# A change to a kernel

A Trainium2 kernel in raw Bass. Each change is traced through the code before it is run; then its result is given, and at the end why.

## The inputs

From the reference program:

~~~python
kernel_name = 'mk_flamingo_gated_d2_seqx_r4_34f6e3'
~~~

The reference program's inputs, by name, type and shape:

~~~text
x: float32 [4, 512, 512]
ctx_2048: float32 [4, 512, 512]
mask_BxSxS2_ff0: float32 [4, 512, 512]
g_xattn: float32 [2]
g_ffn: float32 [2]
L0_xattn_wq: float32 [512, 512]
L0_xattn_bq: float32 [512]
L0_xattn_wk: float32 [512, 512]
L0_xattn_bk: float32 [512]
L0_xattn_wv: float32 [512, 512]
L0_xattn_bv: float32 [512]
L0_xattn_wo: float32 [512, 512]
L0_xattn_bo: float32 [512]
L0_ffn_gate_up_packed: int32 [2816, 64]
L0_ffn_gate_up_scales: float16 [4, 2816]
L0_ffn_down_packed: int32 [512, 176]
L0_ffn_down_scales: float16 [11, 512]
L1_xattn_wq: float32 [512, 2048]
L1_xattn_wk: float32 [512, 512]
L1_xattn_wv: float32 [512, 512]
L1_xattn_wo: float32 [2048, 512]
L1_xattn_wk_ctx: float32 [512, 512]
L1_xattn_wv_ctx: float32 [512, 512]
L1_xattn_q_norm_w: float32 [128]
L1_xattn_k_norm_w: float32 [128]
L1_ffn_router_w: float32 [64, 512]
L1_ffn_w_gate: float32 [64, 512, 192]
L1_ffn_w_up: float32 [64, 512, 192]
L1_ffn_w_down: float32 [64, 192, 512]
~~~

## The kernel

This version passes the check below. Parts that the changes do not touch are left out, as marked.

~~~python
from contextlib import ExitStack
import numpy as np
import concourse.bass as bass
from concourse import mybir
ALU = mybir.AluOpType
ACT = mybir.ActivationFunctionType
AX = mybir.AxisListType
F32 = mybir.dt.float32
F32R = mybir.dt.float32r
BF16 = mybir.dt.bfloat16
F16 = mybir.dt.float16
I32 = mybir.dt.int32
U32 = mybir.dt.uint32
P = 128
B = 4
# ... lines 16 to 18 left out
NT = S // P
T = B * S
TILES = T // P
# ... lines 22 to 39 left out
def clear_all(eng, sems):
    numbers = sorted(sem.num for sem in sems)
    while numbers:
        first = numbers[0]
        run = [n for i, n in enumerate(numbers) if n == first + i]
        eng.sem_clear(range(first, first + len(run)))
# ... lines 46 to 83 left out
def mm3(pe, out, lhsT, rhs, first, last, **kw):
    (lh, ll), (rh, rl) = lhsT, rhs
    pe.matmul(out, ll, rh, start=first, stop=False, **kw)
# ... lines 87 to 91 left out
def layer_norm(dve, step, var_ready, rstd_ready, turn, x, m, xn):
# ... lines 93 to 95 left out
    dve.wait_ge(rstd_ready, turn + 1)
    step(dve.tensor_scalar(xn, x, m["mv"][:, 0:1], m["rstd"][:], ALU.subtract, ALU.mult))
def norm_buffers(st):
    return {"stats": st.sb("stats", [P, 6], F32), "mv": st.sb("mv", [P, 2], F32),
            "ve": st.sb("ve", [P, 1], F32), "rstd": st.sb("rstd", [P, 1], F32)}
def quantise(dve, step, x, m, out):
    step(dve.tensor_reduce(m["amax"][:], x, AX.X, ALU.max, apply_absolute_value=True))
    step(dve.tensor_scalar(m["s"][:], m["amax"][:], float(np.float32(1 / 127)), 1e-8, ALU.mult, ALU.max))
    step(dve.reciprocal(m["sinv"][:], m["s"][:]))
    step(dve.tensor_scalar(m["scaled"][:], x, m["sinv"][:], 127.0, ALU.mult, ALU.min))
    step(dve.tensor_scalar(m["scaled"][:], m["scaled"][:], -127.0, ROUND, ALU.max, ALU.add))
    return dve.tensor_scalar(out, m["scaled"][:], ROUND, None, ALU.subtract)
def constants(st, nc):
    c = {"ident": st.sb("ident", [P, P], F32), "identb": st.sb("identb", [P, P], BF16),
         "ones": st.sb("ones", [P, P], F32), "mhalf": st.sb("mhalf", [P, 1], F32)}
    return c
def make_constants(pool, c, made):
    pool.memset(c["ident"][:], 0.0).then_inc(made, 1)
    pool.memset(c["ones"][:], 1.0).then_inc(made, 1)
    pool.memset(c["mhalf"][:], -0.5).then_inc(made, 1)
    pool.wait_ge(made, 3)
    pool.affine_select(out=c["ident"][:], in_=c["ident"][:], compare_op=ALU.not_equal, fill=1.0, base=0,
                       pattern=[[-1, P]], channel_multiplier=1).then_inc(made, 1)
    pool.wait_ge(made, 4)
    pool.tensor_copy(c["identb"][:], c["ident"][:]).then_inc(made, 1)
CONSTS = 5
GROUPS0 = TILES * 4
JOBS_OF_NEXT = {1: [("K", 0)], 2: [("K", 1)], 3: [("K", 2)], 4: [("K", 3)], 5: [("X", 0)], 6: [("X", 1)], 7: [("X", 2)],
                8: [("X", 3), ("S", 0)], 9: [("Q", 0)], 10: [("Q", 1)], 11: [("Q", 2)], 12: [("Q", 3), ("V", 0)],
# ... lines 125 to 131 stand in the diff
    if G >= 6 and (G - 6) % 4 == 0 and (G - 6) // 4 < TILES:
        jobs.append(("t", (G - 6) // 4, 0))
    if G >= 7 and (G - 7) % 4 == 0 and (G - 7) // 4 < TILES:
        jobs.append(("p", (G - 7) // 4, 0))
    return jobs
# ... lines 137 to 146 stand in the diff
        bank[job] = at
        before[job] = last.get(at)
        rank[job] = (by, count[by] + 1)
        count[by] += 1
        last[at] = job
    return {job: n + 1 for n, job in enumerate(jobs)}, bank, rank, before
def layer0_attention(nc, d, x_out):
    with ExitStack() as ctx:
        st = Stage(nc, ctx, "a0")
        sb, ps, sem = st.sb, st.ps, st.sem
        c = constants(st, nc)
        gate = sb("gate", [P, 1], F32)
        wqT = sb("wqT", [P, KC, D], BF16)
        woT = sb("woT", [P, KC, D], BF16)
        swq = sb("swq", [P, KC], F32)
        bqs = sb("bqs", [P, KC], F32)
        bk = sb("bk", [P, KC], F32)
        swo_row = sb("swo_row", [P, D], F32)
        bv_row = sb("bv_row", [P, D], F32)
        bo_row = sb("bo_row", [P, D], F32)
        wk = [sb(f"wk{i}", [P, KC, D], F32R) for i in range(2)]
        wv = [sb(f"wv{i}", [P, KC, D], F32R) for i in range(2)]
        bank = [ps(f"bank{i}", [P, 512], F32) for i in range(8)]
        prepare_layer0_weights(nc, d, c, gate, wqT, woT, swq, bqs, bk, swo_row, bv_row, bo_row, wk, wv, bank)
        x4 = sb("x4", [P, 3, NT, D], F32)
        ctx_f = sb("ctx_f", [P, KC, S], F32)
        ctx_s = [sb(f"ctx_s{i}", [P, KC, S], F32R) for i in range(2)]
# ... lines 174 to 200 left out
                 "sx_out q_raw q_made scored shifted expd turned ev_act ev_dve weighed oT_out backed o_part o_scaled o_round "
                 "o_quant gbo_made x_biased y_made added step_dve")
        s = {n: sem(n) for n in names.split()}
        x_loaded = [sem(f"x_loaded{i}") for i in range(3)]
        mask_loaded = [sem(f"mask_loaded{i}") for i in range(2)]
        stored = [sem(f"stored{i}") for i in range(3)]
        number, job_bank, rank, before = job_tables()
        free = {"act": s["free_act"], "dve": s["free_dve"]}
        x_src = d["x"].rearrange("b (t p) n -> b p t n", p=P)
        mask_src = d["mask"].rearrange("b (t p) n -> (b t) p n", p=P)
        ctxT_src = d["ctxT"].rearrange("b (k p) s -> b p k s", p=P)
        x_dst = x_out.rearrange("(g p) n -> g p n", p=P)
        with nc.Block() as block:
            @block.sync
            def _(sp):
                def load(b):
                    if b:
                        sp.wait_ge(s["c_lo"], KC * b)
                    sp.dma_start(ctx_f[:], ctxT_src[b]).then_inc(s["c_loaded"], 16)
                    if b >= 3:
                        sp.wait_ge(stored[b % 3], 16 * NT)
                    sp.dma_start(x4[:, b % 3], x_src[b]).then_inc(x_loaded[b % 3], 16)
                def load_mask(t):
                    sp.dma_start(mask[:, t % 2], mask_src[t]).then_inc(mask_loaded[t % 2], 16)
                def store(t):
                    sp.wait_ge(s["added"], t + 1)
                    sp.dma_start(x_dst[t], x4[:, t // NT % 3, t % NT]).then_inc(stored[t // NT % 3], 16)
# ... lines 228 to 239 stand in the diff
                for i in range(3):
                    sp.wait_ge(stored[i], 16 * NT * len(range(i, B, 3)))
            @block.gpsimd
            def _(pool):
                pool.memset(mhalf4[:], -0.5).then_inc(s["mhalf_made"], 1)
                def context_lo(b):
                    for i in range(KC):
                        pool.wait_ge(s["c_hi"], KC * b + i + 1)
                        pool.tensor_tensor(ctx_s[1][:, i], ctx_f[:, i], ctx_s[0][:, i].bitcast(F32), ALU.subtract).then_inc(s["c_lo"], 1)
                def normalise(b):
                    pool.wait_ge(s["stat_ready"], b + 1)
                    pool.tensor_tensor(rstd[:], ve[:], mhalf4[:], ALU.pow).then_inc(s["rstd_ready"], 1)
                    pool.wait_ge(s["rstd_ready"], b + 1)
                    for t in range(NT):
                        pool.tensor_scalar(xn[:, t], x4[:, b % 3, t], negm[:, t:t + 1], rstd[:, t:t + 1],
                                           ALU.add, ALU.mult).then_inc(s["normed"], 1)
                def quantise_x(b):
                    pool.wait_ge(s["x_scaled"], b + 1)
                    for t in range(NT):
                        pool.tensor_scalar(xn[:, t], xn[:, t], xinv[:, t:t + 1], ROUND, ALU.mult, ALU.add).then_inc(s["x_round"], 1)
                        pool.tensor_scalar(diag[:, t], c["ident"][:], xs[:, t:t + 1], 1.0, ALU.mult, ALU.mult).then_inc(s["diagonal"], 1)
                        pool.wait_ge(s["x_round"], NT * b + t + 1)
                        pool.tensor_scalar(qx[:, t], xn[:, t], -ROUND, 1.0, ALU.add, ALU.mult).then_inc(s["x_quant"], 1)
                def bias_x(t):
                    xt = x4[:, t // NT % 3, t % NT]
                    pool.tensor_tensor(xt, xt, bo_row[:], ALU.add).then_inc(s["x_biased"], 1)
                def quantise_o(t):
                    u = t % 2
                    pool.wait_ge(s["o_scaled"], t + 1)
                    if t:
                        pool.wait_ge(s["job_done"], number[("t", t - 1, 0)])
                    pool.tensor_scalar(rounded[:], o[:, u], oinv[:, u:u + 1], ROUND, ALU.mult, ALU.add).then_inc(s["o_round"], 1)
                    pool.wait_ge(s["o_round"], t + 1)
                    pool.tensor_scalar(qo[:], rounded[:], -ROUND, 1.0, ALU.add, ALU.mult).then_inc(s["o_quant"], 1)
                def add(t):
                    xt = x4[:, t // NT % 3, t % NT]
                    pool.wait_ge(s["x_biased"], t + 1)
                    pool.wait_ge(s["y_made"], t + 1)
                    pool.tensor_tensor(xt, xt, y[:], ALU.add).then_inc(s["added"], 1)
                pool.tensor_scalar(bo_row[:], bo_row[:], gate[:], 1.0, ALU.mult, ALU.mult).then_inc(s["gbo_made"], 1)
                pool.wait_ge(s["gbo_made"], 1)
                context_lo(0)
                normalise(0)
                quantise_x(0)
                for G in range(GROUPS0 + DRAIN0):
                    g, b = G % 16, G // 16
                    if G >= 5 and (G - 5) % 4 == 0 and (G - 5) // 4 < TILES:
                        quantise_o((G - 5) // 4)
                    if b + 1 < B:
                        if g == 0:
                            context_lo(b + 1)
                        if g == 1:
                            normalise(b + 1)
                        if g == 4:
# ... lines 294 to 301 stand in the diff
                    if b:
                        act.wait_ge(s["job_done"], number[("V", b - 1, 3)])
                    act.wait_ge(s["c_loaded"], 16 * (b + 1))
                    for i in range(KC):
                        act.activation(ctx_s[0][:, i], ctx_f[:, i], ACT.Copy).then_inc(s["c_hi"], 1)
                def evict(job):
                    kind, b, i = job
                    if kind not in "KXt":
                        return
                    src = bank[job_bank[job]]
                    act.wait_ge(s["job_done"], number[job])
                    if kind == "K":
                        act.activation(k[:, b % 2, i], src[:], ACT.Identity, bias=bk[:, i:i + 1]).then_inc(s["free_act"], 1)
                    elif kind == "X":
                        act.activation(qxT[:, :, i * P:i * P + P],
                                       src[:, :].bitcast(BF16)[:, 0:D].rearrange("p (k n) -> p k n", k=KC),
                                       ACT.Copy).then_inc(s["free_act"], 1)
                    else:
                        act.activation(qoT[:].rearrange("p k n -> p (k n)"), src[:, :].bitcast(BF16)[:, 0:D],
                                       ACT.Copy).then_inc(s["free_act"], 1)
                def make_q(job):
                    kind, b, i = job
                    if kind == "Q":
                        act.wait_ge(s["q_raw"], KC * b + i + 1)
                        act.activation(q[:, b % 2, i], qraw[:, i % 2], ACT.Identity, scale=swq[:, i:i + 1],
                                       bias=bqs[:, i:i + 1]).then_inc(s["q_made"], 1)
                def exp(n):
                    if n >= 4 * GROUPS0:
                        return
                    T, h = n // H0, n % H0
                    act.wait_ge(s["shifted"], n + 1)
# ... lines 333 to 339 stand in the diff
                        act.wait_ge(s["weighed"], (n - RING0) // 4 + 1)
                    act.activation(probT[:, n % RING0], turn_ps[n % 2][:], ACT.Copy).then_inc(s["ev_act"], 1)
                def copy_out(G):
                    if 0 <= G < GROUPS0:
                        act.wait_ge(s["weighed"], G + 1)
                        if G >= 2:
                            act.wait_ge(s["backed"], G - 1)
                        act.activation(oT[:, G % 2], o_ps[:, 0:P], ACT.Copy).then_inc(s["oT_out"], 1)
                context_hi(0)
                for job in JOBS_OF_FIRST:
# ... lines 350 to 367 stand in the diff
            @block.tensor
            def _(pe):
                def do(job):
                    kind, b, i = job
                    to = bank[job_bank[job]]
                    if before[job]:
                        by, nth = rank[before[job]]
                        pe.wait_ge(free[by], nth)
                    if kind in "KV":
                        if i == 0:
                            pe.wait_ge(s["c_lo"], KC * b + KC)
                        for a in range(KC):
                            if kind == "K":
                                mm = mm3(pe, to[:], [w[:, a, i * P:i * P + P] for w in wk], [x[:, a] for x in ctx_s],
                                         a == 0, a == KC - 1)
                            else:
                                mm = mm3(pe, to[:], [x[:, a, i * P:i * P + P] for x in ctx_s], [w[:, a] for w in wv],
                                         a == 0, a == KC - 1)
                    elif kind == "X":
                        pe.wait_ge(s["x_quant"], NT * b + i + 1)
                        for a in range(KC):
                            mm = pe.transpose(to[:, :].bitcast(BF16)[:, a * P:a * P + P], qx[:, i, a * P:a * P + P], c["identb"][:])
                    elif kind == "S":
                        pe.wait_ge(s["diagonal"], NT * b + NT)
                        mm = pe.matmul(to[:], c["ones"][:], diag[:].rearrange("p t n -> p (t n)"), start=True, stop=True)
                    elif kind == "Q":
                        if i == 0:
# ... lines 395 to 406 left out
                def scores(G):
                    if G >= GROUPS0:
                        return
                    T, j = G // 4, G % 4
                    b = T // NT
                    u = b % 2
                    if G % 16 == 0:
                        pe.wait_ge(s["q_made"], KC * b + KC)
                        by, nth = rank[("K", b, 3)]
                        pe.wait_ge(free[by], nth)
                    if G == 0:
                        by, nth = rank[("V", 0, 3)]
                        pe.wait_ge(free[by], nth)
                    if G:
                        pe.wait_ge(s["shifted"], 4 * G)
                    for i in range(4):
                        pe.matmul(bank[i][:], q[32 * i:32 * i + 32, u, j, T % NT * P:T % NT * P + P],
                                  k[32 * i:32 * i + 32, u, j], start=True, stop=True).then_inc(s["scored"], 1)
                def turn(n):
                    if n >= 4 * GROUPS0:
                        return
                    G, i = n // 4, n % 4
                    pe.wait_ge(s["expd"], n + 1)
                    if i >= 2:
                        pe.wait_ge((s["ev_act"], s["ev_dve"])[i % 2], 2 * G + 1)
                    elif G:
                        pe.wait_ge((s["ev_act"], s["ev_dve"])[i % 2], 2 * G)
                    for a in range(4):
                        mm = pe.transpose(turn_ps[n % 2][:, a * P:a * P + P], prob[:, n % RING0, a * P:a * P + P], c["ident"][:])
                    mm.then_inc(s["turned"], 1)
                def weigh(G):
                    if not 0 <= G < GROUPS0:
                        return
                    b, j = G // 16, G % 4
                    if G % 16 == 0:
                        by, nth = rank[("V", b, 3)]
                        pe.wait_ge(free[by], nth)
                    pe.wait_ge(s["ev_act"], 2 * G + 2)
                    pe.wait_ge(s["ev_dve"], 2 * G + 2)
                    if G:
                        pe.wait_ge(s["o_part"], G)
                    for a in range(4):
                        for i in range(4):
                            h = 4 * j + i
                            mm = pe.matmul(o_ps[32 * i:32 * i + 32, 0:P], v[:, b % 2, a, h * D0:h * D0 + D0],
                                           probT[:, (4 * G + i) % RING0, a * P:a * P + P], start=(a == 0), stop=(a == 3))
                    mm.then_inc(s["weighed"], 1)
                def back(G):
                    if 0 <= G < GROUPS0:
                        pe.wait_ge(s["oT_out"], G + 1)
                        pe.transpose(o_ps[:, P:2 * P], oT[:, G % 2], c["ident"][:]).then_inc(s["backed"], 1)
                for job in JOBS_OF_FIRST:
                    do((job[0], 0, job[1]))
                scores(0)
# ... lines 461 to 474 stand in the diff
                step = Chain(dve, s["step_dve"])
                def statistics(b, t0, t1):
                    if t0 == 0:
                        dve.wait_ge(x_loaded[b % 3], 16 * (b // 3 + 1))
                        if b:
                            dve.wait_ge(s["normed"], NT * b)
                    for t in range(t0, t1):
                        step(dve.bn_stats(stats[:, t], x4[:, b % 3, t]))
                        step(dve.bn_aggr(mv[:, t], stats[:, t]))
                    if t1 == NT:
                        dve.tensor_scalar(negm[:], mv[:, :, 0:1].rearrange("p t a -> p (t a)"), -1.0, None, ALU.mult)
                        dve.tensor_scalar(ve[:], mv[:, :, 1:2].rearrange("p t a -> p (t a)"), LN_EPS, None, ALU.add).then_inc(s["stat_ready"], 1)
                def scale_x(b, t0, t1):
                    if t0 == 0 and b:
                        dve.wait_ge(s["x_quant"], NT * b)
                    for t in range(t0, t1):
                        dve.wait_ge(s["normed"], NT * b + t + 1)
                        step(dve.tensor_reduce(xmax[:, t:t + 1], xn[:, t], AX.X, ALU.max, apply_absolute_value=True))
                    if t1 == NT:
                        step(dve.tensor_scalar(xs[:], xmax[:], float(np.float32(1 / 127)), 1e-8, ALU.mult, ALU.max))
                        dve.reciprocal(xinv[:], xs[:]).then_inc(s["x_scaled"], 1)
                def evict(job):
                    kind, b, i = job
                    if kind in "KXt":
                        return
                    src = bank[job_bank[job]]
                    dve.wait_ge(s["job_done"], number[job])
                    if kind == "S":
                        dve.tensor_copy(sx_row[:], src[:]).then_inc(s["free_dve"], 1)
                    elif kind == "Q":
                        if i == 0:
                            by, nth = rank[("S", b, 0)]
                            dve.wait_ge(s["free_dve"], nth)
                        if KC * b + i >= 2:
                            dve.wait_ge(s["q_made"], KC * b + i - 1)
                        dve.tensor_tensor(qraw[:, i % 2], src[:], sx_row[:], ALU.mult).then_inc(s["free_dve"], 1)
                        dve.wait_ge(s["free_dve"], rank[job][1])
                        dve.sem_inc(s["q_raw"], 1)
                    elif kind == "V":
                        dve.tensor_tensor(v[:, b % 2, i], src[:], bv_row[:], ALU.add).then_inc(s["free_dve"], 1)
                    else:
                        if b:
                            dve.wait_ge(s["added"], b)
                        dve.scalar_tensor_tensor(y[:], src[:], osg[:, b % 2:b % 2 + 1], swo_row[:], ALU.mult, ALU.mult).then_inc(s["free_dve"], 1)
                        dve.wait_ge(s["free_dve"], rank[job][1])
                        dve.sem_inc(s["y_made"], 1)
                def shift(n):
                    if n >= 4 * GROUPS0:
                        return
                    T = n // H0
                    if n % H0 == 0:
                        dve.wait_ge(mask_loaded[T % 2], 16 * (T // 2 + 1))
                    dve.wait_ge(s["scored"], n + 1)
                    if n >= RING0:
                        dve.wait_ge(s["turned"], n - RING0 + 1)
                    dve.tensor_tensor_reduce(prob[:, n % RING0], bank[n % 4][:], mask[:, T % 2], -1.0, 3.0e38, ALU.add, ALU.min,
                                             nmax[:, n % RING0:n % RING0 + 1]).then_inc(s["shifted"], 1)
                def copy_turned(n):
                    if not 0 <= n < 4 * GROUPS0:
                        return
                    dve.wait_ge(s["turned"], n + 1)
                    if n >= RING0:
                        dve.wait_ge(s["weighed"], (n - RING0) // 4 + 1)
                    dve.tensor_copy(probT[:, n % RING0], turn_ps[n % 2][:]).then_inc(s["ev_dve"], 1)
                def scale_out(G):
                    if not 0 <= G < GROUPS0:
                        return
                    T, j = G // 4, G % 4
                    u = T % 2
                    dve.wait_ge(s["expd"], 4 * G + 4)
                    step(dve.reciprocal(rinv[:, G % 2], rsum[:, u, 4 * j:4 * j + 4]))
                    dve.wait_ge(s["backed"], G + 1)
                    if j == 0 and T >= 2:
                        dve.wait_ge(s["o_round"], T - 1)
                    dve.tensor_tensor(o[:, u, j * P:j * P + P].rearrange("p (h e) -> p h e", h=4),
                                      o_ps[:, P:2 * P].rearrange("p (h e) -> p h e", h=4),
                                      rinv[:, G % 2].rearrange("p (h e) -> p h e", e=1).to_broadcast([P, 4, D0]),
                                      ALU.mult).then_inc(s["o_part"], 1)
                    if j == 3:
                        dve.wait_ge(s["o_part"], G + 1)
                        if T >= 2:
                            dve.wait_ge(s["o_round"], T - 1)
                        step(dve.tensor_reduce(omax[:, u:u + 1], o[:, u], AX.X, ALU.max, apply_absolute_value=True))
                        step(dve.tensor_scalar(os[:, u:u + 1], omax[:, u:u + 1], float(np.float32(1 / 127)), 1e-8, ALU.mult, ALU.max))
                        step(dve.tensor_scalar(osg[:, u:u + 1], os[:, u:u + 1], gate[:], None, ALU.mult))
                        dve.reciprocal(oinv[:, u:u + 1], os[:, u:u + 1]).then_inc(s["o_scaled"], 1)
                dve.wait_ge(s["mhalf_made"], 1)
                statistics(0, 0, NT)
                scale_x(0, 0, NT)
                for job in JOBS_OF_FIRST:
# ... lines 565 to 580 stand in the diff
                            statistics(b + 1, 2 * g, 2 * g + 2)
                        if g in (3, 4):
                            scale_x(b + 1, 2 * (g - 3), 2 * (g - 3) + 2)
        st.clear()
def prepare_layer0_weights(nc, d, c, gate, wqT, woT, swq, bqs, bk, swo_row, bv_row, bo_row, wk, wv, bank):
    with ExitStack() as ctx:
        st = Stage(nc, ctx, "w0")
        sb, sem = st.sb, st.sem
        nat = [sb(f"nat{i}", [P, KC, D], F32) for i in range(2)]
        full = [sb(f"full{i}", [P, KC, D], F32) for i in range(2)]
        q_int = [sb(f"q_int{i}", [P, KC, D], BF16) for i in range(2)]
        tmp = sb("tmp", [P, KC, D], F32)
        bq = sb("bq", [P, KC], F32)
        amax, scale, inv = (sb(n, [P, 2, KC], F32) for n in ("amax", "scale", "inv"))
        diag = sb("diag", [P, KC, P], F32)
        loaded, made, rounded, turned, copied, spread, spread_out, split_hi, split_lo, step_dve, gated = (
            sem(n) for n in "loaded made rounded turned copied spread spread_out split_hi split_lo step_dve gated".split())
        LOADS = 9
        with nc.Block() as block:
            @block.sync
            def _(sp):
                for to, of in ((nat[0], "L0_wq"), (nat[1], "L0_wo"), (full[0], "L0_wkT"), (full[1], "L0_wvT")):
                    sp.dma_start(to[:], d[of].rearrange("(k p) n -> p k n", p=P)).then_inc(loaded, 16)
                sp.dma_start(bq[:], d["L0_bq"].rearrange("(p k) -> p k", p=P)).then_inc(loaded, 16)
                sp.dma_start(bk[:], d["L0_bk"].rearrange("(p k) -> p k", p=P)).then_inc(loaded, 16)
                sp.dma_start(bv_row[:], row_of(d["L0_bv"], 0, D)).then_inc(loaded, 16)
                sp.dma_start(bo_row[:], row_of(d["L0_bo"], 0, D)).then_inc(loaded, 16)
                sp.dma_start(gate[:], row_of(d["g_xattn"], 0, 1)).then_inc(loaded, 16)
# ... lines 609 to 633 left out
            def _(dve):
# ... lines 635 to 650 left out
                for w, to in enumerate((wqT, woT)):
# ... lines 652 to 658 left out
                for i, w in enumerate((wk, wv)):
# ... lines 660 to 667 left out
def dequantise_fp4(nc, d, gu, dn):
    with ExitStack() as ctx:
# ... lines 670 to 682 left out
        shift = sb("shift", [P, 1], I32)
# ... lines 684 to 686 left out
        with nc.Block() as block:
            @block.sync
            def _(sp):
                sp.dma_start(shift[:], d["shifts"]).then_inc(shift_loaded, 16)
                for n, (src, r, col, ssrc, g, w, _to) in enumerate(work):
# ... lines 692 to 701 left out
            def _(act):
                for n, (*_, w, to) in enumerate(work):
# ... lines 704 to 706 left out
            def _(dve):
# ... lines 708 to 713 left out
                for n, (*_, w, to) in enumerate(work):
                    dve.wait_ge(loaded[n % 2], 32 * (n // 2 + 1))
                    wd = words[n % 2][:, 0:w]
                    step(dve.tensor_scalar(code[:, 0:w], wd, shift[:], 7, ALU.logical_shift_right, ALU.bitwise_and))
                    step(dve.tensor_scalar(sign[:, 0:w], wd, shift[:], 8, ALU.logical_shift_right, ALU.bitwise_and))
# ... lines 719 to 735 left out
def layer0_ffn(nc, d, x_in, x_out):
    with ExitStack() as ctx:
# ... lines 738 to 768 left out
        ROUNDS = TILES // SUB // 2
        with nc.Block() as block:
# ... lines 771 to 830 left out
            def _(pe):
                pe.wait_ge(consts_made, CONSTS)
                with pe.Fori(0, ROUNDS) as n:
                    def turn(u):
                        for t in range(SUB):
                            pe.wait_ge(normed, u * SUB + t + 1)
                            for k in range(KC):
                                mm = pe.transpose(xT_ps[t][:, k * P:k * P + P], xn[:, t, k * P:k * P + P], c["ident"][:])
                            mm.then_inc(x_turned, 1)
# ... lines 840 to 863 left out
                    turn(0)
                    up(0)
                    turn(1)
# ... lines 867 to 904 left out
                    def add(u):
                        for t in range(SUB):
                            k = u * SUB + t
                            dve.wait_ge(squared, k + 1)
                            dve.tensor_scalar(ms[:], ss[:], 1.0 / D, RMS_EPS, ALU.mult, ALU.add).then_inc(ms_ready, 1)
                            dve.wait_ge(rms_ready, k + 1)
                            step(dve.tensor_tensor(rg[:], rr[:], gate[:], ALU.mult))
                            step(dve.scalar_tensor_tensor(x[u][:, t], y_ps[t][:], rg[:], x[u][:, t], ALU.mult, ALU.add))
                            dve.sem_inc(y_used, 1)
                        dve.sem_inc(x_ready, 1)
# ... lines 915 to 940 left out
def layer1_projections(nc, d, x_in, scr):
    with ExitStack() as ctx:
# ... lines 943 to 979 left out
        ITEMS = TILES * TURNED
# ... lines 981 to 990 left out
        with nc.Block() as block:
            @block.sync
            def _(sp):
                def load(g):
                    u = g % 2
                    if g >= 2:
                        sp.wait_ge(s["normed"], g - 1)
                        sp.wait_ge(s["c_lo"], g - 1)
                    sp.dma_start(x[:, u], x_src[g]).then_inc(x_loaded[u], 16)
                    sp.dma_start(cx[:, u], ctxT_src[g // NT, g % NT]).then_inc(c_loaded[u], 16)
# ... lines 1001 to 1007 left out
                def store_turned(n):
                    b, t, j = n // TURNED // NT, n // TURNED % NT, n % TURNED
                    slot = n % RING_T
                    for i, ready in enumerate((s["t_hi"], s["t_lo"])):
# ... lines 1012 to 1019 left out
                def store_v(n):
                    b, t = n // 2 // NT, n // 2 % NT
                    blk = t + NT if n % 2 == 0 else t
                    for i, ready in enumerate((s["v_hi"], s["v_lo"])):
                        sp.wait_ge(ready, n + 1)
                        sp.dma_start(scr["v"][i][b][:, blk], vs[i][:, n % 2].bitcast(F32)).then_inc(v_stored[n % 2], 16)
                load(0)
                load_weight(0)
                load_weight(1)
                for i, n in enumerate(("L1_q_norm", "L1_k_norm")):
# ... lines 1030 to 1035 left out
                load(1)
                for half in range(2, 2 * CHUNKS):
                    load_weight(half)
                for ck in range(TILES * CHUNKS + LAG + 1):
                    g, ch = ck // CHUNKS, ck % CHUNKS
                    if ch == 0 and 1 < g + 1 < TILES:
                        load(g + 1)
                    if g < TILES and ch in (V_SELF, V_CTX):
# ... lines 1044 to 1053 left out
                for u in range(2):
                    sp.wait_ge(v_stored[u], 32 * TILES)
                    sp.wait_ge(r_stored[u], 16 * (TILES // 2))
            @block.gpsimd
            def _(pool):
# ... lines 1059 to 1075 left out
                def add(g, j):
                    n = g * TURNED + j
                    k = rope_no(n)
                    pool.wait_ge(s["rotated"], k + 1)
                    pool.tensor_tensor(roped[:, n % 3], roped[:, n % 3], rot[:, k % 2], ALU.add).then_inc(s["added"], 1)
# ... lines 1081 to 1087 left out
                for g in range(TILES):
# ... lines 1089 to 1092 left out
                    if g + 1 < TILES:
# ... lines 1094 to 1103 left out
                root(TILES - 1, Q_CHUNKS + 1, TURNED, s["c_root"])
            @block.scalar
            def _(act):
# ... lines 1107 to 1121 left out
                for ck in range(TILES * CHUNKS + LAG):
                    g, ch = ck // CHUNKS, ck % CHUNKS
                    if g < TILES:
# ... lines 1125 to 1144 left out
                        if ch == V_SELF and g + 1 < TILES:
# ... lines 1146 to 1151 left out
            def _(pe):
# ... lines 1153 to 1160 left out
                def turn(n):
                    g, j = n // TURNED, n % TURNED
                    if j < Q_CHUNKS:
                        pe.wait_ge(s["added"], rope_no(n) + 1)
                    elif j == Q_CHUNKS:
                        pe.wait_ge(s["self_scaled"], g + 1)
                    else:
                        pe.wait_ge(s["ctx_scaled"], g + 1)
                    if n >= 3:
                        pe.wait_ge(s["t_lo"], n - 2)
                    for k in range(4):
                        mm = pe.transpose(t_ps[n % 3][:, k * P:k * P + P], roped[:, n % 3, k * P:k * P + P], c["ident"][:])
                    mm.then_inc(s["turned_ps"], 1)
                turn_x(0)
                for ck in range(TILES * CHUNKS + LAG):
                    g, ch = ck // CHUNKS, ck % CHUNKS
                    if g < TILES:
# ... lines 1178 to 1191 left out
                        if ch == Q_CHUNKS and g + 1 < TILES:
                            turn_x(g + 1)
                    if ck - LAG in ITEM_AT:
                        turn(ITEM_AT[ck - LAG])
            @block.vector
            def _(dve):
# ... lines 1198 to 1271 left out
                for ck in range(TILES * CHUNKS + LAG):
                    g, ch = ck // CHUNKS, ck % CHUNKS
                    if g < TILES:
                        if ch <= Q_CHUNKS:
                            rope(ck)
                        if ch == 1 and g + 1 < TILES:
                            statistics(g + 1)
                        if ch == 2 and g + 1 < TILES:
                            norm(g + 1)
                        if ch == V_SELF:
                            value_lo(2 * g)
                            scale_self(g)
                            if g + 1 < TILES:
# ... lines 1285 to 1293 left out
def layer1_scratch(nc):
    def pair(name, shape):
        return [nc.dram_tensor(f"{name}_{p}", shape, F32, kind="Internal").ap() for p in ("hi", "lo")]
    return {"q": pair("l1_q", (B, NT, P, Q_CHUNKS, 512)), "k": pair("l1_k", (B, P, G1, M1)),
            "v": pair("l1_v", (B, P, M1 // P, 512)),
            "r": nc.dram_tensor("l1_r", (B, NT, P, Q_CHUNKS, 4), F32, kind="Internal").ap()}
BIG = -1e30
HEADS1 = TILES * H1
PAIRS1 = HEADS1 // 2
AHEAD1 = 3
def layer1_attention(nc, d, x_in, scr, x_out):
    with ExitStack() as ctx:
# ... lines 1306 to 1343 left out
        with nc.Block() as block:
            @block.sync
            def _(sp):
# ... lines 1347 to 1383 left out
                for quad in range(TILES * 4):
                    tile, g = quad // 4, quad % 4
                    b = tile // NT
                    if quad and (quad - 1) // 4 % NT == NT - 1 and (quad - 1) // 16 + 1 < B:
# ... lines 1388 to 1390 left out
                    if quad + 3 < TILES * 4:
# ... lines 1392 to 1394 left out
                    if tile % NT == NT - 1 and b + 1 < B:
                        load_k(b + 1, g)
                    if g == 2 and tile:
                        sp.wait_ge(s["added"], tile)
                        sp.dma_start(x_dst[tile - 1], x[:, (tile - 1) % 2]).then_inc(x_stored[(tile - 1) % 2], 16)
                        if tile + 1 < TILES:
                            sp.wait_ge(x_stored[(tile - 1) % 2], 16 * ((tile - 1) // 2 + 1))
                            load_x(tile + 1)
                sp.wait_ge(s["added"], TILES)
                sp.dma_start(x_dst[TILES - 1], x[:, (TILES - 1) % 2]).then_inc(x_stored[(TILES - 1) % 2], 16)
                for u in range(2):
                    sp.wait_ge(x_stored[u], 16 * (TILES // 2))
# ... lines 1407 to 1419 left out
            def _(act):
                def exp(k):
                    if k >= HEADS1:
                        return
                    w, u, h = width(k), k // H1 % 2, k % H1
                    act.wait_ge(s["maxed"], k + 1)
                    if k >= 4:
                        act.wait_ge(s["turned"], 2 * (k - 4) + 2)
                    act.activation(prob[:, k % 4, 0:w], s_ps[:, k % 2, 0:w], ACT.Exp, bias=nb[:, k % 4:k % 4 + 1],
                                   scale=rs[:, u, h:h + 1], accum_out=rsum[:, k % 4:k % 4 + 1]).then_inc(s["expd"], 1)
# ... lines 1430 to 1447 left out
                exp(0)
                exp(1)
                for k in range(HEADS1 + 2):
# ... lines 1451 to 1454 left out
                    exp(k + 2)
# ... lines 1456 to 1458 left out
            def _(pe):
# ... lines 1460 to 1479 left out
                def turn(k):
                    pe.wait_ge(s["weighted"], k + 1)
                    for i, n in ((0, 4), (1, blocks(k) - 4)):
                        if k:
                            pe.wait_ge(s["t_lo"], 2 * (k - 1) + i + 1)
                        for m in range(n):
                            mm = pe.transpose(t_ps[i][:, m * P:m * P + P], prob[:, k % 4, (i * 4 + m) * P:(i * 4 + m + 1) * P],
                                              c["ident"][:])
                        mm.then_inc(s["turned"], 1)
# ... lines 1489 to 1516 left out
                for k in range(HEADS1 + 4):
                    if k < HEADS1:
                        turn(k)
# ... lines 1520 to 1575 left out
                def add(tile):
                    dve.wait_ge(s["projected"], (tile + 1) * H1)
                    dve.scalar_tensor_tensor(x[:, tile % 2], y_ps[:], gate[:], x[:, tile % 2], ALU.mult, ALU.add).then_inc(s["added"], 1)
# ... lines 1579 to 1596 left out
E = 64
TOP = 8
CAP = P
ROW = D + E
OUT_ROWS = T + CAP
def route(nc, d, x_in, table, out, slots):
    with ExitStack() as ctx:
# ... lines 1604 to 1621 left out
        first = sb("first", [E, CAP], F32)
# ... lines 1623 to 1637 left out
        with nc.Block() as block:
            @block.sync
            def _(sp):
# ... lines 1641 to 1647 left out
                with sp.Fori(0, B // 2) as n:
# ... lines 1649 to 1656 left out
            def _(pool):
# ... lines 1658 to 1661 left out
                with pool.Fori(0, B // 2) as n:
# ... lines 1663 to 1667 left out
            def _(act):
                act.wait_ge(s["consts_loaded"], 64)
                act.activation(gate[:], gate[:], ACT.Tanh).then_inc(s["gated"], 1)
                with act.Fori(0, B // 2) as n:
# ... lines 1672 to 1682 left out
            def _(pe):
                pe.wait_ge(s["consts_made"], CONSTS)
                pe.wait_ge(s["consts_loaded"], 64)
                with pe.Fori(0, B // 2) as n:
# ... lines 1687 to 1706 left out
                pe.transpose(slot_ps[:], first[:], c["ident"][0:E, 0:E]).then_inc(s["slots_turned"], 1)
            @block.vector
            def _(dve):
# ... lines 1710 to 1713 left out
                with dve.Fori(0, B // 2) as n:
# ... lines 1715 to 1762 left out
                for r in range(CAP // TOP):
                    step(dve.max(first[:, r * TOP:r * TOP + TOP], keyT[:]))
                    step(dve.match_replace(keyT[:], first[:, r * TOP:r * TOP + TOP], keyT[:], 0.0))
                step(dve.tensor_scalar(empty[:], first[:], 0.0, None, ALU.is_equal))
                step(dve.tensor_tensor(empty[:], empty[:], slot_no[:], ALU.mult))
                step(dve.tensor_tensor(first[:], empty[:], first[:], ALU.subtract))
                dve.tensor_scalar(first[:], first[:], float(T), None, ALU.add).then_inc(s["firsts_ready"], 1)
# ... lines 1770 to 1776 left out
def experts(nc, d, table, out, slots):
    with ExitStack() as ctx:
# ... lines 1779 to 1799 left out
        with nc.Block() as block:
            @block.sync
            def _(sp):
                def load(e, u):
                    for i in range(2):
                        sp.dma_start(wgu[u][:, i], gu_src[i][e]).then_inc(w_loaded[u], 16)
                    sp.dma_start(wd[u][:], d_src[e]).then_inc(w_loaded[u], 16)
                for u in range(AHEAD):
                    load(u, u)
                with sp.Fori(0, E // AHEAD - 1) as n:
                    for u in range(AHEAD):
                        wait_apart(sp, s["consts_made"], s["y_done"], n * AHEAD + (u + 1))
                        load(n * AHEAD + (u + AHEAD), u)
# ... lines 1813 to 1849 left out
            def _(pe):
                pe.wait_ge(s["consts_made"], CONSTS)
                def turn(i):
                    for k in range(KC):
                        mm = pe.transpose(x_ps[i % 2][:, k * P:k * P + P], xg[i][:, k * P:k * P + P], c["ident"][:])
                    mm.then_inc(s["x_turned"], 1)
                pe.wait_ge(gathered[0], 16)
                turn(0)
                with pe.Fori(0, E // AHEAD) as n:
                    for u in range(AHEAD):
# ... lines 1860 to 1869 left out
                        turn((u + 1) % AHEAD)
# ... lines 1871 to 1938 left out
def kernel(**inputs):
# ... lines 1940 to 1950 left out
    return r.results[0]["out_rows"][:T].reshape(B, S, D)
~~~

## The check

Each version is built for the chip and then run in the instruction-level simulator with its race detector on. The run must end, and the outputs must be finite and agree with the reference within bounds. A version can fail by a data race, a semaphore race, a deadlock, NaN or inf, wrong values, a read of memory that it has not written, or a refusal by the build. The simulator fills memory that was never written with NaN and refuses most reads of bytes that still belong to an earlier tile.

## Change 1, to the kernel above

~~~diff
--- before.py
+++ after.py
@@ -125,7 +125,7 @@
                 13: [("V", 1)], 14: [("V", 2)], 15: [("V", 3)]}
 JOBS_OF_FIRST = [("K", 0), ("K", 1), ("K", 2), ("K", 3), ("X", 0), ("X", 1), ("X", 2), ("X", 3), ("S", 0),
                  ("Q", 0), ("Q", 1), ("Q", 2), ("Q", 3), ("V", 0), ("V", 1), ("V", 2), ("V", 3)]
-DRAIN0 = 4
+DRAIN0 = 6
 RING0 = 6
 def out_jobs(G):
     jobs = []
@@ -137,10 +137,16 @@
 def next_jobs(G):
     b = G // 16 + 1
     return [(kind, b, i) for kind, i in JOBS_OF_NEXT.get(G % 16, [])] if b < B else []
+def jobs_of(G):
+    return out_jobs(G) + next_jobs(G) if G >= 0 else []
+def early_jobs(G):
+    return jobs_of(G)[:-1]
+def late_jobs(G):
+    return jobs_of(G)[-1:]
 def job_tables():
     first = [(kind, 0, i) for kind, i in JOBS_OF_FIRST]
     jobs, bank, rank, count, last, before = [], {}, {}, {"act": 0, "dve": 0}, {}, {}
-    for n, job in enumerate(first + [j for G in range(GROUPS0 + DRAIN0) for j in out_jobs(G) + next_jobs(G)]):
+    for n, job in enumerate(first + [j for G in range(GROUPS0 + DRAIN0) for j in jobs_of(G)]):
         by = "act" if job[0] in "KXt" else "dve"
         at = n % 4 if n < len(first) else 7
         jobs.append(job)
@@ -228,12 +234,13 @@
                 load(0)
                 load_mask(0)
                 load_mask(1)
+                load(1)
                 for t in range(TILES):
-                    if t % NT == 0 and t // NT + 1 < B:
-                        load(t // NT + 1)
                     sp.wait_ge(s["shifted"], H0 * (t + 1))
                     if t + 2 < TILES:
                         load_mask(t + 2)
+                    if t % NT == NT - 1 and t // NT + 2 < B:
+                        load(t // NT + 2)
                     if t:
                         store(t - 1)
                 store(TILES - 1)
@@ -294,8 +301,8 @@
                             quantise_x(b + 1)
                     if G >= 6 and (G - 6) % 4 == 0 and (G - 6) // 4 < TILES:
                         bias_x((G - 6) // 4)
-                    if G >= 7 and (G - 7) % 4 == 0 and (G - 7) // 4 < TILES:
-                        add((G - 7) // 4)
+                    if G >= 8 and (G - 8) % 4 == 0 and (G - 8) // 4 < TILES:
+                        add((G - 8) // 4)
             @block.scalar
             def _(act):
                 def context_hi(b):
@@ -333,7 +340,7 @@
                     act.activation(prob[:, n % RING0], prob[:, n % RING0], ACT.Exp, bias=nmax[:, n % RING0:n % RING0 + 1], scale=-1.0,
                                    accum_out=rsum[:, T % 2, h:h + 1]).then_inc(s["expd"], 1)
                 def copy_turned(n):
-                    if n >= 4 * GROUPS0:
+                    if not 0 <= n < 4 * GROUPS0:
                         return
                     act.wait_ge(s["turned"], n + 1)
                     if n >= RING0:
@@ -350,18 +357,19 @@
                     evict((job[0], 0, job[1]))
                     make_q((job[0], 0, job[1]))
                 for G in range(GROUPS0 + DRAIN0):
+                    if G:
+                        copy_turned(4 * G - 2)
                     exp(4 * G)
                     exp(4 * G + 1)
-                    for job in next_jobs(G - 1) if G else []:
-                        evict(job)
                     copy_turned(4 * G)
                     exp(4 * G + 2)
+                    for job in late_jobs(G - 1):
+                        evict(job)
+                    exp(4 * G + 3)
+                    for job in early_jobs(G):
+                        evict(job)
                     copy_out(G - 1)
-                    exp(4 * G + 3)
-                    copy_turned(4 * G + 2)
-                    for job in out_jobs(G):
-                        evict(job)
-                    for job in next_jobs(G - 1) if G else []:
+                    for job in jobs_of(G - 2):
                         make_q(job)
                     if G % 16 == 0 and G // 16 + 1 < B:
                         context_hi(G // 16 + 1)
@@ -461,14 +469,14 @@
                 for G in range(GROUPS0 + DRAIN0):
                     turn(4 * G)
                     turn(4 * G + 1)
+                    scores(G + 1)
+                    turn(4 * G + 2)
+                    for job in early_jobs(G):
+                        do(job)
                     weigh(G - 1)
-                    turn(4 * G + 2)
-                    scores(G + 1)
-                    for job in out_jobs(G):
-                        do(job)
+                    turn(4 * G + 3)
                     back(G - 1)
-                    turn(4 * G + 3)
-                    for job in next_jobs(G):
+                    for job in late_jobs(G):
                         do(job)
             @block.vector
             def _(dve):
@@ -565,16 +573,12 @@
                     evict((job[0], 0, job[1]))
                 for G in range(GROUPS0 + DRAIN0):
                     g, b = G % 16, G // 16
-                    shift(4 * G)
+                    for i in range(4):
+                        shift(4 * G + i)
+                    scale_out(G - 2)
                     copy_turned(4 * G - 1)
-                    shift(4 * G + 1)
-                    scale_out(G - 2)
-                    shift(4 * G + 2)
-                    for job in next_jobs(G - 1) if G else []:
-                        evict(job)
-                    shift(4 * G + 3)
                     copy_turned(4 * G + 1)
-                    for job in out_jobs(G):
+                    for job in late_jobs(G - 1) + early_jobs(G):
                         evict(job)
                     if b + 1 < B:
                         if g in (0, 1):
~~~

### Trace

1. Hunks in order.
   - DRAIN0 goes from 4 to 6.
   - `jobs_of`, `early_jobs` and `late_jobs` are new; `job_tables` iterates `jobs_of`.
   - SP: `load(1)` moves ahead of the loop and later loads go to `t % NT == NT - 1` (x4, ctx_f, c_loaded, x_loaded, stored).
   - Pool: `add` moves from G=4t+7 to G=4t+8.
   - ACT: `copy_turned` gets a lower guard. Copy 4G+2 moves to group G+1. Evictions are split late/early, and `make_q` lags two groups.
   - PE: scores come earlier, early jobs go before `weigh`, and the late job goes last (banks 0-3, turn_ps, o_ps, bank 7).
   - DVE: four shifts first, then scale_out, two copies, and the evictions.

2. Sizes from the code: 16 groups per batch, NT=4, B=4, so TILES=16 and GROUPS0=64. KC is 4 (`KC * b + KC` with jobs 0..3).
   - Job lists: G=6 [t0,X1], G=7 [p0,X2], G=8 [X3,S], G=12 [Q3,V0], G=50 [t11], G=66 [t15], G=67 [p15].
   - None has more than two entries, so early holds at most one job. A lone job is late.

3. Do the ranks still match execution order? The table runs through early(G), late(G) per G. PE issues them in that order. ACT and DVE both evict late(G-1), then early(G), which is the same sequence filtered by engine. `number` and `rank` therefore still count the right increments. At G=0, `jobs_of(-1)` and `jobs_of(-2)` are empty.

4. Drain.
   - The last G is 69. copy_turned(254) and copy_turned(255) run at G=64, weigh(63) and back(63) at G=64, scale_out(63) at G=65.
   - quantise_o(15) runs at G=65. t15 is done on PE at 66 and evicted by ACT at 67. p15 is done at 67 and evicted by DVE at 68. add(15) runs at 68 (8+60).
   - `range(70)` covers all of it. With 4 it would have stopped at 67, so the raised constant is needed and sufficient.

5. Score banks. scores(G+1) waits `shifted` 4(G+1), which DVE reaches after its first four instructions of group G.
   - shift(4G+3) needs scored 4G+4, from scores(G) in PE group G-1. It also needs turned 4G-2, i.e. turn(4G-3), placed before scores(G) on PE. No cycle.
   - Banks 0-3 are rewritten only after all four reads, so no bank conflict.

6. turn_ps.
   - turn(4G) waits ev_act 2G; the 2G-th ACT copy is 4G-2, now first in ACT group G and needing only PE group G-1's turn.
   - turn(4G+1) waits ev_dve 2G, which is copy 4G-1 in DVE group G, behind scale_out(G-2).
   - scale_out(G-2) needs back(G-2) in PE group G-1, which needs copy_out(G-2) in ACT group G-1. All earlier, so this closes.
   - turn(4G+2) needs copy 4G and turn(4G+3) needs copy 4G+1. Both are issued once their own turns are done and before any eviction that waits on PE's later work.

7. probT ring of 6. The delayed ACT copy n=4G+2 waits weighed (4G-4)//4+1 = G, i.e. weigh(G-1) in PE group G. For n=10 (G=2): slot 4, old tenant n=4 of group 1, wait weighed 2. Correct. ACT runs it in group G+1.
   - Could PE be stuck before weigh(G-1), now that early(G) precedes it? early(G) waits for the eviction of late(G-1). ACT does that in group G after exp(4G+2); DVE does it after copy 4G+1. Neither needs weigh(G-1).

8. Early jobs' inputs.
   - t(t) at G=4t+6 needs quantise_o(t), Pool group 4t+5, fed by scale_out(4t+3) in DVE group 4t+5.
   - X3 at 8 needs x_quant from Pool group 4. p(0) follows t0, which ACT evicts in group 6.
   - PE lines 395 to 406, which hold the inner waits of Q and t, are left out. The verdict does not assume a defect there.

9. The tightest spot is Q3 at G=12. DVE group 12 evicts Q2 and then Q3; Q3 waits `q_made` KC*b+2, i.e. Q1 converted.
   - make_q(Q1) is in ACT group 12 (jobs_of(10)), after copy_out(11), which waits weigh(11), which on PE follows Q3's matmuls.
   - PE Q3 waits the eviction of Q2. That needs only make_q(Q0), in ACT group 11.
   - weigh(11) needs ev_dve 24 (copy 47) and o_part 11 (scale_out(10)), both ahead of the evictions in DVE group 12.
   - Chain: Q2 evicted, Q3 matmul, weigh, copy_out, make_q(Q1), Q3 evicted, V0. It is acyclic, and qraw[1] is not overwritten early.
   - Q3 is converted in ACT group 14; scores(16) asks for q_made 8 in PE group 15. Closed.

10. o_ps is one bank used by PE, ACT and DVE, and the Trainium skill says different engines on one bank and quadrant collide even at disjoint columns. The waits form weigh(G), `weighed`, copy_out(G), `oT_out`, back(G), `backed`, scale_out(G), `o_part`, weigh(G+1). Every access is serial whatever the new issue order. Moving early jobs ahead of weigh touches only bank 7.

11. Bank 7. Each do waits `free[by]` for `before[job]`. Late(G) waits for early(G)'s eviction, ACT after exp(4G+3) or DVE at the end of group G. A p eviction also waits `added` t, which is add(t-1) at Pool group 4t+4, before DVE group 4t+7. The single y is safe. osg[u] is rewritten only at DVE group 4t+13.

12. Pool. At G=20 the order is quantise_x(2), then add(3). quantise_x waits x_scaled from DVE group 20. DVE reaches it, since p3's eviction in group 19 needs only add(2) from Pool 16. At G=16 context_lo(2) waits for ACT's context_hi(2), which needs V(1,3) from PE group 15 and c_loaded 48. In the last batch p11 is evicted in DVE group 52 and added in Pool group 52.

13. SP loads. load(1) waits c_lo 4, after batch 0's readers of ctx_f, and x4 slot 1 is unused. load(2) at t=3 waits shifted 64 and c_lo 8 (Pool G=0); slot 2 is unused. load(3) at t=7 waits c_lo 12 and stored[0] 64; stores 0..3 were issued at t=1..4, so SP does not wait on itself.
    - Could SP starve anyone? Store(t-1) at step t waits add(t-1), Pool group 4t+4, while mask t+3 is first needed in DVE group 4t+12. load(2) is issued before store(2), ahead of ACT group 16. Closed.
    - The skill warns that DMAs in flight on one semaphore can fill each other's counts. stored[0] is awaited at the total of all four stores then issued, and c_loaded never has two loads in flight, because of the c_lo wait.

14. Same-engine hazards on DVE. Consecutive shifts use distinct prob and nmax slots. Q2 then Q3 use qraw[0] and qraw[1], with free_dve waited. Copies 4G-1 and 4G+1 use different probT slots. rsum of tile T is read by group 4T+5; exp for T+2 waits a `shifted` from group 4T+8. prob is reused only past `turned`.

15. No fault was found. The riskiest new arrangement is Q3 as an early job with make_q two groups behind. It is closed by `dve.wait_ge(s["q_made"], KC * b + i - 1)`, met by make_q(Q1) in ACT group 12. The delayed copy 4G+2 is closed by its `weighed` wait. The forecast is a pass; the remaining risk lies in the PE job lines left out.

Verdict before the run: it passes the check (chance of passing: 88 in 100).

### Result

The version passed the check. It also gave the right result on a Trainium2 chip.

## Why change 1 passed

A near version deadlocked:

~~~text
DeadlockException: Deadlock detected!
simulate(): machine quiescent with 13 timeline(s) still parked — deadlock:
  Core 0: ACT waits for SP, SP waits for PL, PL waits for ACT.
  The program has branches, so an instruction said to be still to come may never run.
  Core 0: ACT is stuck at I-936 (Activation, kernel.py:312): a0_c_loaded (Sem111) is 32 and must be >= 48. SP I-256 (DMACopy, kernel.py:225) would add 16, but comes 1 instruction after I-254, where SP is stuck; 1 more instruction would add to it.
[cut]
~~~

From that version to this one:

~~~diff
--- before.py
+++ after.py
@@ -235,10 +235,11 @@
                 load_mask(0)
                 load_mask(1)
+                load(1)
                 for t in range(TILES):
-                    if t % NT == 0 and t // NT + 1 < B:
-                        load(t // NT + 1)
                     sp.wait_ge(s["shifted"], H0 * (t + 1))
                     if t + 2 < TILES:
                         load_mask(t + 2)
+                    if t % NT == NT - 1 and t // NT + 2 < B:
+                        load(t // NT + 2)
                     if t:
                         store(t - 1)
~~~

The weakest place is the ring SP, ACT, Pool around the third context load. At Pool group 16, `context_lo(2)` comes before `add(2)`, now at G=16 (`G >= 8`, 2*4+8). `context_lo(2)` waits `c_hi`, which ACT's `context_hi(2)` raises only after `c_loaded` 48, so after SP's `load(2)`.

The version that passed has `load(t // NT + 2)` under `t % NT == NT - 1`. `load(2)` is therefore issued in trip t=3, ahead of `store(2)`, and needs only `shifted` 64, `c_lo` 8, which is raised in Pool group 0, and, through `store(1)` ahead of it, `added` 2 from Pool group 12. The ring stays open.

In the near version `load(2)` stood at the head of trip t=4, after `store(2)` in trip t=3. That store waits `added` 3, from `add(2)`, behind `context_lo(2)`. The message fits: `a0_c_loaded` is 32 (loads 0 and 1) and must be 48, and "ACT waits for SP, SP waits for PL, PL waits for ACT". It does not name SP's semaphore; likely `added`.

The kernel before the change had the late load too, but its `add(2)` ran at G=15, ahead of `context_lo(2)`. The deciding rule comes from the code: waits in one engine's program block everything behind them. The message confirms the cycle.

The trace in hindsight. Step 13 decided it: "load(2) is issued before store(2), ahead of ACT group 16" is the exact order that the near version lacked. Steps 11 and 12 supply its numbers.

Step 6 is false in "needing only PE group G-1's turn": copy 4G-2 also waits `weighed` G-1, from `weigh(G-2)`. That too is in PE group G-1, so the conclusion stands.

Step 4 is loose in "the raised constant is needed and sufficient": the last useful group is 68, so `DRAIN0 = 5` would do (not run).

Step 15 ranks Q3 as riskiest; the near run points to the load order instead.

Step 8 admits that PE's inner waits for Q and t are left out, and step 10's single bank for `o_ps` rests on a left-out declaration. The pass and the chip's right result settle the doubt about those PE lines for this version.

To carry over. When a change delays a consumer such as `add` by one group, recheck each store that waits on it and each load queued behind that store: if the delayed step now follows, on its own engine, a wait fed by that load, issue the load before the store, or the step ahead of that wait.
